# A change to a kernel

A Trainium2 kernel in raw Bass for eight cores. Each change is traced through the code before it is run; then its result is given, and at the end why.

## The inputs

From the reference program:

~~~python
kernel_name = 'mk_recurrent_d1_jaxref_1024_739be9'
~~~

The reference program's inputs, by name, type and shape, before any split over the cores:

~~~text
L0_attn_x: float32 [16, 4096, 1024]
L0_attn_time_decay: float32 [1024]
L0_attn_time_first: float32 [1024]
L0_attn_time_mix_k: float32 [1, 1, 1024]
L0_attn_time_mix_v: float32 [1, 1, 1024]
L0_attn_time_mix_r: float32 [1, 1, 1024]
L0_attn_Wk: float32 [1024, 1024]
L0_attn_Wv: float32 [1024, 1024]
L0_attn_Wr: float32 [1024, 1024]
L0_attn_Wo: float32 [1024, 1024]
L0_ffn_W_fc: float32 [4096, 1024]
L0_ffn_b_fc: float32 [4096]
L0_ffn_A_fc: float32 [16, 1024]
L0_ffn_B_fc: float32 [4096, 16]
L0_ffn_W_proj: float32 [1024, 4096]
L0_ffn_b_proj: float32 [1024]
L0_ffn_A_proj: float32 [16, 4096]
L0_ffn_B_proj: float32 [1024, 16]
~~~

## The kernel

This version passes the check below. Parts that the changes do not touch are left out, as marked.

~~~python
import numpy as np
import ml_dtypes
import concourse.bass as bass
import concourse.mybir as mybir
from concourse.bass_utils import run_bass_kernel_spmd
from contextlib import ExitStack
F32 = mybir.dt.float32
BF16 = mybir.dt.bfloat16
AF = mybir.ActivationFunctionType
ALU = mybir.AluOpType
AX = mybir.AxisListType
BF = ml_dtypes.bfloat16
C = 1024
CB = 8
FF = 4096
FB = 32
R = 16
TC = 512
NCH = 16
NCORE = 8
ROWS = 2 * 4096
XW = TC + 2
NSLAB = 56
RING = 8
MAGIC = 12582912.0
CAP = float(2 ** 40)
A_LEN = 50
def use_mid(i):
    return A_LEN * i + (8 if i == 0 else 0)
def use_r(i, db):
    return A_LEN * i + db + (0 if i == 0 else 1)
def use_fc(i, fb):
    return A_LEN * i + 9 + fb
def use_mid2(i):
    return A_LEN * i + 41
def use_pj(i, g):
    return A_LEN * i + 42 + g
def slab_r(i, db):
    return NSLAB * i + db
def slab_fc(i, fb):
    return NSLAB * i + 8 + 6 * (fb // 4) + fb % 4 + (2 if i == 0 else 0)
def slab_k(i, db):
    return NSLAB * i + 8 + 6 * db + (0 if i == 0 else 4)
def slab_v(i, db):
    return slab_k(i, db) + 1
def is_cast(n):
    if n < NSLAB:
        return n < 8 or (n - 8) % 6 < 2
    return n < NSLAB + 8 or (n < 2 * NSLAB and (n - NSLAB - 8) % 6 >= 4)
def is_rounded(n):
    return n < NSLAB and not is_cast(n)
def is_kept(n):
    return is_rounded(n) or (n >= NSLAB and is_cast(n))
def landed(n):
    return 16 * sum(1 for m in range(n % RING, n + 1, RING)
                    if is_cast(m) == is_cast(n) and not is_rounded(m))
def kept(n):
    return 16 * sum(1 for m in range(n % RING, n, RING) if is_kept(m))
FC_REST = [fb for fb in range(FB) if fb % 4]
FC_AT = [24 + fb // 4 if fb % 4 == 0 else FC_REST.index(fb) for fb in range(FB)]
PJ_AT = [16, 17, 18, 19] + list(range(16)) + list(range(20, 32))
def build_nc():
    nc = bass.Bass("TRN2", target_bir_lowering=False,
                   dynamic_dma_scratch_size=2048)
    def din(name, shape, dt=F32):
        return nc.dram_tensor(name, shape, dt, kind="ExternalInput").ap()
    xd = din("xd", [ROWS, C])
    xt = din("xt", [NCH * C, TC])
    y = nc.dram_tensor("y", [ROWS, C], F32, kind="ExternalOutput").ap()
# ... lines 70 to 78 left out
    def scratch(name, shape):
        return nc.dram_tensor(name, shape, BF16, kind="Internal").ap()
    tok = nc.dram_tensor("tok", [4, TC], F32, kind="Internal").ap()
    wk_s = scratch("wk_s", [C, C]); wv_s = scratch("wv_s", [C, C])
    wr_s = scratch("wr_s", [C, C]); wfc_s = scratch("wfc_s", [FF, C])
    with ExitStack() as ctx:
        def sb(name, shape, dt=F32):
            return ctx.enter_context(nc.sbuf_tensor(name, shape, dt))
# ... lines 87 to 90 left out
        with nc.sbuf_tensor("first", [128, 2048], F32) as staged:
# ... lines 92 to 106 left out
        s_eyef = sb("s_eyef", [128, 128])
# ... lines 108 to 112 left out
        vw = sb("vw", [128, 8])
        pm = sb("pm", [128, 24])
        am = sb("am", [128, 2])
        scl = sb("scl", [128, 8])
        cst = sb("cst", [128, 2])
        st = sb("st", [128, 48])
        mv = sb("mv", [128, 8])
        rs = sb("rs", [128, 4])
        car = sb("car", [128, 24])
        bt = sb("bt", [128, 8])
        bh = sb("bh", [128, 24], BF16)
        with nc.sbuf_tensor("stg", [128, 32 * 1024], F32) as staged:
            stg = staged
        xld = sb("xld", [128, 2048])
        xnn = sb("xnn", [128, 4096], BF16)
        wo = sb("wo", [128, CB * 1024], BF16)
        wpj = sb("wpj", [128, FB * 1024], BF16)
        h = sb("h", [128, FB * 512], BF16)
        xres, gt = xg[:, 0:1536], xg[:, 1536:2560]
        terms_f = xr[:, :].bitcast(F32)
        e1, ab, ee = terms_f[:, 0:512], terms_f[:, 512:1536], terms_f[:, 1536:2048]
        xraw = xnn[:, :].bitcast(F32)
        def place(n, count=1):
            return stg[:, n * 1024:(n + count) * 1024]
        transit = xg[:, 0:2048]
# ... lines 138 to 140 left out
                    xv[:, :].bitcast(F32), terms_f, transit])
        PA = ctx.enter_context(nc.psum_tensor("PA", [128, 2048], F32))
        PK = ctx.enter_context(nc.psum_tensor("PK", [128, 1024], F32))
        PV = ctx.enter_context(nc.psum_tensor("PV", [128, 1024], F32))
        def sem(name):
            return ctx.enter_context(nc.semaphore("sem_" + name))
        pe_small = sem("pe_small"); pe_T = sem("pe_T")
        pe_mid = sem("pe_mid"); pe_w = sem("pe_w"); pe_fc = sem("pe_fc")
        pe_mid2 = sem("pe_mid2"); pe_pj = sem("pe_pj"); pe_o = sem("pe_o")
        a_A = sem("a_A"); a_T = sem("a_T"); a_ew = sem("a_ew"); a_q = sem("a_q"); a_fq = sem("a_fq")
        a_lv = sem("a_lv"); a_rs = sem("a_rs")
        a_a = sem("a_a"); a_b = sem("a_b"); a_e = sem("a_e")
        a_ln = sem("a_ln"); a_rd = sem("a_rd")
        v_const = sem("v_const"); v_vw = sem("v_vw")
        v_pm = sem("v_pm"); v_pmx = sem("v_pmx"); v_am = sem("v_am"); v_sc = sem("v_sc")
# ... lines 156 to 170 left out
        q_xt = [sem(f"q_xt{s}") for s in range(4)]
# ... lines 172 to 178 left out
        N_SMALL = 5
        ALONE = (3, 7, 11, 15)
        MOVED = {41: 1, 42: -1}
        def bank_a(n):
            if n >= A_LEN:
                n += MOVED.get(n % A_LEN, 0)
            return PA[:, (n % 4) * 512:(n % 4 + 1) * 512]
        def bank_k(db):
            return PK[:, (db % 2) * 512:(db % 2 + 1) * 512]
        def bank_v(db):
            return PV[:, (db % 2) * 512:(db % 2 + 1) * 512]
        def bank_t(tb):
            return bank_k(tb).bitcast(BF16)
        def slot(n):
            return ring[:, (n % RING) * 1024:(n % RING + 1) * 1024]
        tmk, tmv, tmr = vec[:, 16:24], vec[:, 24:32], vec[:, 32:40]
        xn3 = xn_ct[:, :].rearrange("p (cb t) -> p cb t", t=XW)
        ext3 = ext[:, :].rearrange("p (a t) -> p a t", t=513)
        car3 = car[:, :].rearrange("p (db a) -> p db a", a=3)
        mv3 = mv[:, :].rearrange("p (t two) -> p t two", two=2)
        oe, qe, pe_ = ext[:, 0:513], ext[:, 513:1026], ext[:, 1026:1539]
        with nc.Block() as block:
            @block.tensor
            def _(e):
                def open_a(n):
                    if n >= A_LEN and n % A_LEN in (41, 42, 45):
                        e.wait_ge(a_A, n - 3 + {41: 1, 42: -1, 45: 1}[n % A_LEN])
                    elif n >= 4:
                        e.wait_ge(a_A, n - 3)
                    return bank_a(n)
                def slab(n):
                    if is_rounded(n):
                        e.wait_ge(v_fq, 4 * ((n - 8) // 6) + (n - 8) % 6 - 1)
                    else:
                        e.wait_ge((q_cs if is_cast(n) else q_sl)[n % RING], landed(n))
                    return slot(n)
                def turn(c, tb):
                    e.wait_ge(v_xn, 4 * c + tb + 1)
                    if tb >= 2:
                        e.wait_ge(a_T, 4 * c + tb - 1)
                    elif c > 0:
                        e.wait_ge(v_e1, 8 * (c - 1) + 7 + tb)
                    for cb in range(CB):
                        t = e.transpose(bank_t(tb)[:, cb * 128:(cb + 1) * 128],
                                        xnn[:, tb * 1024 + cb * 128:
                                            tb * 1024 + (cb + 1) * 128], s_eyeb[:, :])
                    t.then_inc(pe_T, 1)
                def product(dst, w, rhs, width, off, done):
                    for cb in range(CB):
                        o = cb * width + off
                        t = e.matmul(dst, w[:, cb * 128:(cb + 1) * 128],
                                     rhs[:, o:o + 512], start=(cb == 0), stop=(cb == 7))
                    t.then_inc(done, 1)
                def middle(i):
                    p = open_a(use_mid(i))
                    for cb in range(CB):
                        if i == 1 and cb == 0:
                            e.wait_ge(a_T, 8)
                        if i > 1:
                            e.wait_ge(v_xt, 8 * (i - 2) + cb + 1)
                        o = cb * XW + 2
                        t = e.matmul(p, afc[:, cb * 128:(cb + 1) * 128],
                                     xn_ct[:, o:o + 512], start=(cb == 0), stop=(cb == 7))
                    t.then_inc(pe_mid, 1)
                def receive(i):
                    e.wait_ge(v_mr, 8 * (i + 1))
                    for db in range(8):
                        p = open_a(use_r(i, db))
                        product(p, slab(slab_r(i, db)), xr, 512, 0, pe_w)
                def key_value(i, db):
                    if db == 0:
                        e.wait_ge(v_mv, 8 * (i + 1))
                    if i == 0 and db == 1:
                        e.wait_ge(v_scale, 1)
                    if db >= 2 or i > 0:
                        e.wait_ge(v_e1, 8 * i + db - 1)
                    product(bank_k(db), slab(slab_k(i, db)), xk, 512, 0, pe_w)
                    if db >= 2:
                        e.wait_ge(v_bv, 8 * i + db - 1)
                    elif i > 0:
                        e.wait_ge(v_sg, 8 * (i - 1) + 7 + db)
                    product(bank_v(db), slab(slab_v(i, db)), xv, 512, 0, pe_w)
                def expand(i, db):
                    for fb in range(4 * db, 4 * db + 4):
                        p = open_a(use_fc(i, fb))
                        w = slab(slab_fc(i, fb))
                        for cb in range(CB):
                            o = cb * XW + 2
                            t = e.matmul(p, w[:, cb * 128:(cb + 1) * 128],
                                         xn_ct[:, o:o + 512], start=(cb == 0), stop=False)
                        t.then_inc(pe_w, 1)
                    if db == 0:
                        e.wait_ge(a_A, use_mid(i) + 1)
                    for j in range(4):
                        t = e.matmul(bank_a(use_fc(i, 4 * db + j)),
                                     bfc[32 * j:32 * j + 32, db * 128:(db + 1) * 128],
                                     mid[32 * j:32 * j + 32, :], start=False, stop=True,
                                     tile_position=(32 * j, 0))
                    t.then_inc(pe_fc, 1)
                def project(i, g):
                    tb, half = g // 2, g % 2
                    p = open_a(use_pj(i, g))
                    for fb in range(FB):
                        if g == 0 and fb >= 28:
                            e.wait_ge(a_A, use_fc(i, fb) + 1)
                        o = fb * 1024 + half * 512
                        e.matmul(p, h[:, fb * 512 + tb * 128:fb * 512 + (tb + 1) * 128],
                                 wpj[:, o:o + 512], start=(fb == 0), stop=False)
                def project_end(i, g):
# ... lines 288 to 292 left out
                    e.matmul(bank_a(use_pj(i, g)), mid2[:, tb * 128:(tb + 1) * 128],
                             bpj[:, half * 512:(half + 1) * 512],
                             start=False, stop=True).then_inc(pe_pj, 1)
                def project_first():
                    for g in range(3):
# ... lines 298 to 305 left out
                                     h[:, fb * 512 + tb * 128:fb * 512 + (tb + 1) * 128],
                                     wpj[:, o:o + 512], start=(fb == 0), stop=False)
                def magnitude(m):
                    if m == 1:
                        e.wait_ge(v_e1, 8)
                        e.wait_ge(v_bv, 8)
                    e.wait_ge(v_pmx, m + 1)
                    e.transpose(PK[0:1, 512:640], am[:, 0:1], s_eyef[:, :]
                                ).then_inc(pe_small, 1)
                    e.wait_ge(v_am, m + 1)
                    e.matmul(PV[:, 512:513], s_ones[:, :], am[0:1, 1:2],
                             start=True, stop=True).then_inc(pe_small, 1)
                def middle2(i):
                    p = open_a(use_mid2(i))
                    if i == 0:
                        e.wait_ge(a_A, use_fc(i, FB - 1) + 1)
                    for fb in range(FB):
                        j = fb % 4
                        t = e.matmul(p[32 * j:32 * j + 32, :], apj[:, fb * 32:(fb + 1) * 32],
                                     h[:, fb * 512:(fb + 1) * 512],
                                     start=(fb < 4), stop=(fb >= FB - 4),
                                     tile_position=(0, 32 * j))
                    t.then_inc(pe_mid2, 1)
# ... lines 329 to 371 left out
                for i in range(1, NCH):
                    middle(i)
                    receive(i)
                    for db in range(8):
                        expand(i, db)
                        key_value(i, db)
                    project(i, 0)
                    middle2(i)
                    project(i, 1)
                    project_end(i, 0)
                    project_end(i, 1)
                    output(i, 0)
                    output(i, 1)
# ... lines 385 to 389 left out
            def _(e):
                def tokens(c, tb):
                    if c == 0 and tb >= 2:
                        return first[:, (tb - 2) * 1024:(tb - 1) * 1024]
                    return xld[:, tb % 2 * 1024:(tb % 2 + 1) * 1024]
                def stats(c, tb):
                    m = 4 * c + tb
                    s = tb % 2
                    e.wait_ge(q_x[s], 16 * (m // 2 + 1))
                    if c > 0:
                        e.wait_ge(v_ag, m - 3)
                    for half in range(2):
                        e.bn_stats(st[:, tb * 12 + half * 6:tb * 12 + half * 6 + 6],
                                   tokens(c, tb)[:, half * 512:half * 512 + 512]
                                   ).then_inc(v_st, 1)
                    if c > 0:
                        if c <= 2:
                            e.wait_ge(v_xn, m - 3)
                        else:
                            e.wait_ge(q_tok, 32 * (c - 2))
                        e.wait_ge(a_lv, 2 * c - 2 + tb // 2 + 1)
                    e.wait_ge(v_st, 2 * m + 2)
                    e.bn_aggr(mv[:, 2 * tb:2 * tb + 2], st[:, tb * 12:tb * 12 + 12]
                              ).then_inc(v_ag, 1)
                def normalise(c, tb):
                    m = 4 * c + tb
                    e.wait_ge(a_rs, 2 * c + tb // 2 + 1)
                    e.wait_ge(v_ag, m + 1)
                    if c == 1:
                        e.wait_ge(v_fq, 6)
# ... lines 420 to 423 left out
                def previous(c):
                    if c % 8 == 0:
                        e.memset(xn3[:, :, 1:2], 0.0).then_inc(v_pv, 1)
                    else:
                        e.wait_ge(v_mv, 8 * c)
                        e.tensor_copy(xn3[:, :, 1:2], xn3[:, :, 513:514]
                                      ).then_inc(v_pv, 1)
                def spread(c, cb):
                    k = 8 * (c - 2) + cb
                    raw = xraw[:, cb % 4 * 512:(cb % 4 + 1) * 512]
                    e.wait_ge(q_xt[cb % 4], 16 * (2 * (c - 2) + cb // 4 + 1))
                    if cb == 0:
                        e.wait_ge(q_mb, 32 * (c - 1))
                        e.wait_ge(pe_fc, 8 * c)
                        e.wait_ge(v_pv, c + 1)
                    e.tensor_tensor(raw, raw, mb[:, :], ALU.subtract).then_inc(v_xs, 1)
                    e.wait_ge(v_xs, k + 1)
                    e.tensor_tensor(xn_ct[:, cb * XW + 2:cb * XW + 514], raw, rb[:, :],
                                    ALU.mult).then_inc(v_xt, 1)
                def mix(c, cb):
                    k = 8 * c + cb
                    o = cb * XW
                    now, ago = xn_ct[:, o + 2:o + 514], xn_ct[:, o + 1:o + 513]
                    d = num if cb % 2 == 0 else den
                    if c > 1:
                        e.wait_ge(v_xt, 8 * (c - 2) + cb + 1)
                    elif cb == 0:
                        e.wait_ge(a_T, 4 * (c + 1))
                    if cb == 0:
                        e.wait_ge(v_pv, c + 1)
                        if c > 0:
                            e.wait_ge(v_rw, 8 * c)
                        if c == 1:
                            e.wait_ge(v_qd, 16)
                    if k >= 2:
                        e.wait_ge(v_mv, k - 1)
                    e.tensor_tensor(d[:, :], now, ago, ALU.subtract).then_inc(v_d, 1)
                    e.wait_ge(v_d, k + 1)
                    e.scalar_tensor_tensor(xr[:, cb * 512:(cb + 1) * 512], d[:, :],
                                           tmr[:, cb:cb + 1], ago, ALU.mult, ALU.add
                                           ).then_inc(v_mr, 1)
                    e.scalar_tensor_tensor(xk[:, cb * 512:(cb + 1) * 512], d[:, :],
                                           tmk[:, cb:cb + 1], ago, ALU.mult, ALU.add
                                           ).then_inc(v_mk, 1)
                    e.scalar_tensor_tensor(xv[:, cb * 512:(cb + 1) * 512], d[:, :],
                                           tmv[:, cb:cb + 1], ago, ALU.mult, ALU.add
                                           ).then_inc(v_mv, 1)
                def wkv_front(i, db):
                    k = 8 * i + db
                    if k > 0:
                        e.wait_ge(v_num, k)
                        e.wait_ge(v_co, k)
                    if db == 0:
                        e.wait_ge(v_car, i // 8 + 1)
                    e.tensor_copy(ext3[:, :, 0:1], car3[:, db:db + 1, :].rearrange(
                        "p one a -> p a one")).then_inc(v_ci, 1)
                    e.wait_ge(v_ci, k + 1)
                    e.wait_ge(pe_w, slab_k(i, db) + 1)
                    if i % 8 == 0:
                        e.tensor_scalar(oe[:, 0:1], bank_k(db)[:, 0:1],
                                        vec[:, 8 + db:9 + db], None, ALU.add
                                        ).then_inc(v_o0, 1)
                        e.wait_ge(v_o0, 8 * (i // 8) + db + 1)
                    e.tensor_tensor_scan(oe[:, 1:513], vw[:, db:db + 1].broadcast_to([128, 512]),
                                         bank_k(db), oe[:, 0:1], ALU.add, ALU.max
                                         ).then_inc(v_o, 1)
                    e.wait_ge(v_o, k + 1)
                    e.tensor_tensor(e1[:, :], bank_k(db), oe[:, 0:512], ALU.subtract
                                    ).then_inc(v_e1, 1)
                def wkv_back(i, db):
                    k = 8 * i + db
                    e.wait_ge(a_b, k + 1)
                    e.tensor_scalar(ab[:, :], ab[:, :], 1.0, None, ALU.min
                                    ).then_inc(v_ab, 1)
                    e.wait_ge(v_ab, k + 1)
                    e.tensor_tensor_scan(qe[:, 1:513], ab[:, 0:512], ab[:, 512:1024],
                                         qe[:, 0:1], ALU.mult, ALU.add).then_inc(v_q, 1)
                    e.wait_ge(a_e, k + 1)
                    e.wait_ge(pe_w, slab_v(i, db) + 1)
                    if db > 0:
                        e.wait_ge(v_rw, k)
                    e.scalar_tensor_tensor(num[:, :], ee[:, :], CAP, bank_v(db),
                                           ALU.min, ALU.mult).then_inc(v_n1, 1)
                    e.wait_ge(v_q, k + 1)
                    e.scalar_tensor_tensor(den[:, :], ee[:, :], CAP, qe[:, 0:512],
                                           ALU.min, ALU.add).then_inc(v_den, 1)
                    e.tensor_tensor(ab[:, 512:1024], ab[:, 512:1024], bank_v(db), ALU.mult
                                    ).then_inc(v_bv, 1)
                    e.wait_ge(v_bv, k + 1)
                    e.tensor_tensor_scan(pe_[:, 1:513], ab[:, 0:512], ab[:, 512:1024],
                                         pe_[:, 0:1], ALU.mult, ALU.add).then_inc(v_p, 1)
                    e.wait_ge(v_p, k + 1)
                    e.tensor_copy(car3[:, db:db + 1, :].rearrange("p one a -> p a one"),
                                  ext3[:, :, 512:513]).then_inc(v_co, 1)
                    e.wait_ge(v_n1, k + 1)
                    e.tensor_tensor(num[:, :], num[:, :], pe_[:, 0:512], ALU.add
                                    ).then_inc(v_num, 1)
                def wkv_tail(i, db):
                    k = 8 * i + db
                    e.wait_ge(a_rd, k + 1)
                    e.wait_ge(v_num, k + 1)
                    e.tensor_tensor(num[:, :], num[:, :], den[:, :], ALU.mult
                                    ).then_inc(v_t1, 1)
                    e.wait_ge(v_t1, k + 1)
                    e.wait_ge(a_A, use_r(i, db) + 1)
                    e.tensor_tensor(sr[:, db * 512:(db + 1) * 512], num[:, :],
                                    sr[:, db * 512:(db + 1) * 512], ALU.mult
                                    ).then_inc(v_rw, 1)
                def final(i, g):
                    n = 8 * i + g
                    s, gs = n % 3, g % 2
                    gate = gt[:, gs * 512:(gs + 1) * 512]
                    rest = xres[:, s * 512:(s + 1) * 512]
                    e.wait_ge(a_A, use_pj(i, g) + 1)
                    e.wait_ge(pe_o, n + 1)
                    e.tensor_tensor(gate, gate, bank_v(g), ALU.mult).then_inc(v_sg, 1)
                    e.wait_ge(v_sg, n + 1)
                    e.wait_ge(q_xr[s], 16 * (n // 3 + 1))
                    e.tensor_tensor(rest, rest, gate, ALU.add).then_inc(v_y, 1)
# ... lines 543 to 552 left out
                def largest(s, at, count):
                    e.tensor_reduce(pm[:, s:s + 1], place(at, count), AX.X, ALU.max,
                                    apply_absolute_value=True).then_inc(v_pm, 1)
                def largest_fc(s):
                    e.wait_ge(q_stg[s], 16)
                    largest(s, 4 * s, 4)
                def largest_proj(s):
                    e.wait_ge(q_pj[s - 1], 16)
                    if s == 1:
                        largest(13 + s, 4, 2)
                    else:
                        largest(13 + s, 3 * s, 3)
                def largest_transit(t):
                    e.wait_ge(q_tr, 16 * (t + 1))
                    e.tensor_reduce(pm[:, 8 + t:9 + t], transit, AX.X, ALU.max,
                                    apply_absolute_value=True).then_inc(v_tr, 1)
                def scale(m):
                    if m == 0:
                        e.wait_ge(v_pm, 8)
                        e.tensor_reduce(am[:, 0:1], pm[:, 0:8], AX.X, ALU.max
                                        ).then_inc(v_pmx, 1)
                    else:
                        e.wait_ge(v_pm, 15)
                        e.wait_ge(v_tr, 6)
                        e.wait_ge(pe_small, 2)
                        e.tensor_reduce(am[:, 0:1], pm[:, 8:21], AX.X, ALU.max
                                        ).then_inc(v_pmx, 1)
                    e.wait_ge(pe_small, 2 * m + 1)
                    e.tensor_reduce(am[0:1, 1:2], PK[0:1, 512:640], AX.X, ALU.max
                                    ).then_inc(v_am, 1)
                    e.wait_ge(pe_small, 2 * m + 2)
                    e.tensor_scalar(scl[:, 3 * m:3 * m + 1], PV[:, 512:513], 1.0 / 127.0,
                                    None, ALU.mult).then_inc(v_scale, 1)
                    e.wait_ge(v_scale, m + 1)
                    e.reciprocal(scl[:, 3 * m + 1:3 * m + 2], scl[:, 3 * m:3 * m + 1]
                                 ).then_inc(v_inv, 1)
                    e.wait_ge(v_inv, m + 1)
                    e.tensor_scalar(scl[:, 3 * m + 2:3 * m + 3],
                                    scl[:, 3 * m + 1:3 * m + 2], 2.0, None, ALU.mult
                                    ).then_inc(v_sc, 1)
                def round_fc(fb):
                    n = slab_fc(0, fb)
                    e.wait_ge(a_fq, fb + 1)
                    e.wait_ge(pe_w, n - RING + 1)
                    if kept(n) > 0:
                        e.wait_ge(q_st[n % RING], kept(n))
                    e.tensor_scalar(slot(n), place(FC_AT[fb]), MAGIC, 127.0,
                                    ALU.subtract, ALU.min).then_inc(v_fq, 1)
# ... lines 601 to 633 left out
                for s in range(8):
# ... lines 635 to 645 left out
                    if s == 6:
                        normalise(1, 2)
                        normalise(1, 3)
                    if s < 7:
                        for fb in range(4 * s + 4, 4 * s + 8):
                            round_fc(fb)
                    if s < 6:
                        largest_transit(s)
                    if s >= 2:
                        largest_proj(s - 1)
                    if s == 1:
                        stats(1, 0)
                        stats(1, 1)
                    if s == 4:
                        stats(1, 2)
                        stats(1, 3)
                wkv_tail(0, 7)
                largest_proj(7)
                scale(1)
                split_bias()
                for j in range(16):
                    round_proj(j)
                for g in range(8):
# ... lines 669 to 672 left out
                for i in range(1, NCH):
                    ahead = i + 1 < NCH
                    if i % 8 == 0:
                        e.wait_ge(v_co, 8 * i)
                        e.memset(car[:, :], 0.0).then_inc(v_car, 1)
                    if ahead:
                        stats(i + 1, 0)
                        stats(i + 1, 1)
                    for db in range(8):
                        wkv_front(i, db)
                        if db > 0:
                            wkv_tail(i, db - 1)
                        wkv_back(i, db)
                        if ahead and db == 1:
                            previous(i + 1)
                            stats(i + 1, 2)
                            stats(i + 1, 3)
                    wkv_tail(i, 7)
                    for g in range(8):
                        if ahead and g == 0:
                            for cb in range(4):
                                spread(i + 1, cb)
                                mix(i + 1, cb)
                        final(i, g)
                        if ahead and g in (1, 2):
                            for cb in (2 * g + 2, 2 * g + 3):
                                spread(i + 1, cb)
                                mix(i + 1, cb)
            @block.scalar
            def _(e):
                def deviation(c, pair):
                    lo = 2 * pair
                    e.wait_ge(v_ag, 4 * c + lo + 2)
                    if 0 < c <= 2:
                        e.wait_ge(v_xn, 4 * (c - 1) + lo + 2)
                    elif c > 2:
                        e.wait_ge(q_tok, 32 * (c - 2))
                    e.activation(out=rs[:, lo:lo + 2],
                                 in_=mv3[:, lo:lo + 2, 1:2].rearrange("p t one -> p (t one)"),
                                 func=AF.Ln, bias=cst[:, 0:1]).then_inc(a_lv, 1)
                    e.wait_ge(a_lv, 2 * c + pair + 1)
                    e.activation(out=rs[:, lo:lo + 2], in_=rs[:, lo:lo + 2], func=AF.Exp,
                                 scale=-0.5).then_inc(a_rs, 1)
                def turned(c, tb):
                    e.wait_ge(pe_T, 4 * c + tb + 1)
                    if tb == 0 and c > 0:
                        e.wait_ge(pe_fc, 8 * c)
                        e.wait_ge(v_pv, c + 1)
                    e.copy(xn3[:, :, 2 + tb * 128:2 + (tb + 1) * 128],
                           bank_t(tb).rearrange("p (cb t) -> p cb t", t=128)
                           ).then_inc(a_T, 1)
                def inverse(i, db):
                    k = 8 * i + db
                    e.wait_ge(v_den, k + 1)
                    e.activation(out=den[:, :], in_=den[:, :], func=AF.Ln
                                 ).then_inc(a_ln, 1)
                    e.wait_ge(a_ln, k + 1)
                    e.activation(out=den[:, :], in_=den[:, :], func=AF.Exp, scale=-1.0
                                 ).then_inc(a_rd, 1)
                def terms(i, db):
                    k = 8 * i + db
                    e.wait_ge(v_e1, k + 1)
                    e.activation(out=ab[:, 0:512], in_=e1[:, :], func=AF.Exp, scale=-1.0,
                                 bias=vw[:, db:db + 1]).then_inc(a_a, 1)
                    e.activation(out=ab[:, 512:1024], in_=e1[:, :], func=AF.Exp,
                                 bias=ew[:, db:db + 1]).then_inc(a_b, 1)
                    e.activation(out=ee[:, :], in_=e1[:, :], func=AF.Exp,
                                 bias=vec[:, 8 + db:9 + db]).then_inc(a_e, 1)
                def gate(i, g):
                    n = use_pj(i, g)
                    e.wait_ge(pe_pj, 8 * i + g + 1)
                    if 8 * i + g >= 2:
                        e.wait_ge(v_y, 8 * i + g - 1)
                    e.activation(out=gt[:, (g % 2) * 512:(g % 2 + 1) * 512], in_=bank_a(n),
                                 func=AF.Silu, scale=scl[:, 3:4]).then_inc(a_A, 1)
# ... lines 748 to 754 left out
                def sigmoid(i, db):
                    e.wait_ge(pe_w, slab_r(i, db) + 1)
                    if i > 0 and db == 0:
                        e.wait_ge(pe_o, 8 * i)
                    e.activation(out=sr[:, db * 512:(db + 1) * 512],
                                 in_=bank_a(use_r(i, db)), func=AF.Sigmoid
                                 ).then_inc(a_A, 1)
                def middle(i):
                    e.wait_ge(pe_mid, i + 1)
                    if i > 0:
                        e.wait_ge(pe_fc, 8 * i)
                    e.activation(out=mid[:, :], in_=bank_a(use_mid(i)),
                                 func=AF.Copy, scale=scl[:, 2:3]).then_inc(a_A, 1)
                def middle2(i):
                    e.wait_ge(pe_mid2, i + 1)
                    e.activation(out=mid2[:, :], in_=bank_a(use_mid2(i)), func=AF.Identity,
                                 scale=scl[:, 5:6], bias=s_ones3[:, 0:1]).then_inc(a_A, 1)
                def gelu(i, fb):
                    e.wait_ge(pe_fc, 8 * i + fb // 4 + 1)
                    if i > 0 and fb == 0:
                        e.wait_ge(pe_pj, 8 * i)
                    e.activation(out=h[:, fb * 512:(fb + 1) * 512],
                                 in_=bank_a(use_fc(i, fb)), func=AF.Gelu,
                                 scale=scl[:, 0:1], bias=vec[:, 40 + fb:41 + fb]
                                 ).then_inc(a_A, 1)
                def quotient_fc(fb):
                    part = place(FC_AT[fb])
                    e.activation(out=part, in_=part, func=AF.Identity, scale=scl[:, 1:2],
                                 bias=cst[:, 1:2]).then_inc(a_fq, 1)
                def stage_proj(s):
                    e.wait_ge(v_fq, 4 * s + 4)
                    at, count = (4, 2) if s == 1 else (3 * s, 3)
                    n = at - 4
                    e.dma_start(out=place(at, count).rearrange("p (i c) -> p i c", i=count),
                                in_=w_wpj[n * 128:(n + count) * 128, :].rearrange(
                                    "(i p) c -> p i c", p=128)).then_inc(q_pj[s - 1], 16)
                def pass_pair(t):
                    if t > 0:
                        e.wait_ge(v_tr, t)
                    n = 20 + 2 * t
                    e.dma_start(out=transit.rearrange("p (i c) -> p i c", i=2),
                                in_=w_wpj[n * 128:(n + 2) * 128, :].rearrange(
                                    "(i p) c -> p i c", p=128)).then_inc(q_tr, 16)
# ... lines 798 to 805 left out
                for fb in range(4, 8):
                    quotient_fc(fb)
                for db in range(8):
                    if db > 0:
                        inverse(0, db - 1)
                        terms(0, db)
                        stage_proj(db)
                        if db < 6:
                            pass_pair(db)
                    if db == 2 or db == 5:
                        deviation(1, db // 3)
                    for fb in range(4 * db, 4 * db + 4):
                        gelu(0, fb)
                    if db < 6:
                        for fb in range(4 * db + 8, 4 * db + 12):
                            quotient_fc(fb)
                for tb in range(4):
                    turned(1, tb)
                inverse(0, 7)
                e.wait_ge(v_sc, 2)
                e.wait_ge(v_rw, 8)
                for j in range(16):
                    if 10 <= j < 15:
                        e.wait_ge(q_rr[j - 10], 16)
                    if j not in ALONE:
# ... lines 831 to 853 left out
            def _(e):
                def cast_slab(n, src, row):
                    if n >= RING:
                        e.wait_ge(pe_w, n - RING + 1)
                    if kept(n) > 0:
                        e.wait_ge(q_st[n % RING], kept(n))
                    e.dma_start(out=slot(n), in_=src[row * 128:(row + 1) * 128, :]
                                ).then_inc(q_cs[n % RING], 16)
                def fetch_pair(j):
                    n = 2 * j
                    e.dma_start(out=pairs[j].rearrange("p (i c) -> p i c", i=2),
                                in_=w_wpj[n * 128:(n + 2) * 128, :].rearrange(
                                    "(i p) c -> p i c", p=128)).then_inc(q_rr[j - 10], 16)
# ... lines 867 to 876 left out
                for j in range(4):
                    e.dma_start(out=bfc[32 * j:32 * j + R, :],
                                in_=w_bfcB[R * j:R * (j + 1), :]).then_inc(q_a, 16)
                    e.dma_start(out=bpj[32 * j:32 * j + R, :], in_=w_bpjB[:, :]
                                ).then_inc(q_a, 16)
                for db in range(8):
                    cast_slab(slab_k(0, db), w_wk, db)
                    cast_slab(slab_v(0, db), w_wv, db)
                e.wait_ge(pe_w, slab_k(0, 7) + 1)
                fetch_pair(12)
                e.wait_ge(pe_w, slab_v(0, 7) + 1)
                fetch_pair(13)
                for s in range(4):
# ... lines 890 to 911 left out
                for db in range(8):
                    cast_slab(slab_k(1, db), w_wk, db)
                    cast_slab(slab_v(1, db), w_wv, db)
                e.wait_ge(pe_T, 8)
                for c in range(2, NCH):
                    t = tok[c % 2 * 2:c % 2 * 2 + 2, :]
                    e.wait_ge(v_ag, 4 * c + 4)
                    e.wait_ge(a_rs, 2 * c + 2)
                    e.dma_start(out=t[0:1, :].rearrange("one (t p) -> p (one t)", p=128),
                                in_=mv3[:, :, 0:1].rearrange("p t one -> p (t one)"),
                                allow_slow_non_contiguous=True).then_inc(q_tok, 16)
                    e.dma_start(out=t[1:2, :].rearrange("one (t p) -> p (one t)", p=128),
                                in_=rs[:, :], allow_slow_non_contiguous=True
                                ).then_inc(q_tok, 16)
                    e.wait_ge(q_tok, 32 * (c - 1))
                    if c > 2:
                        e.wait_ge(v_xt, 8 * (c - 2))
                    e.dma_start(out=mb[:, :], in_=t[0:1, :].broadcast_to([128, TC])
                                ).then_inc(q_mb, 16)
                    e.dma_start(out=rb[:, :], in_=t[1:2, :].broadcast_to([128, TC])
                                ).then_inc(q_mb, 16)
                    for cb in range(CB):
                        k = 8 * (c - 2) + cb
                        if k >= 4:
                            e.wait_ge(v_xt, k - 3)
                        r0 = c * C + cb * 128
                        e.dma_start(out=xraw[:, cb % 4 * 512:(cb % 4 + 1) * 512],
                                    in_=xt[r0:r0 + 128, :]).then_inc(q_xt[cb % 4], 16)
            @block.sync
            def _(e):
                def fetch_x(c, tb):
                    m = 4 * c + tb
                    s = tb % 2
                    room = xld[:, s * 1024:(s + 1) * 1024]
                    if c == 0 and tb >= 2:
                        room = first[:, s * 1024:(s + 1) * 1024]
                    elif m >= 10:
                        e.wait_ge(v_ag, m - 1)
                    elif m >= 2:
                        e.wait_ge(v_xn, m - 1)
                    if c == 1 and tb < 2:
                        e.wait_ge(v_fq, 3)
                    e.dma_start(out=room,
                                in_=xd[m * 128:(m + 1) * 128, :]).then_inc(q_x[s], 16)
                def fetch_slab(n, src, row):
                    e.wait_ge(pe_w, n - RING + 1)
                    if is_kept(n - RING):
                        e.wait_ge(q_st[n % RING], kept(n))
                    e.dma_start(out=slot(n), in_=src[row * 128:(row + 1) * 128, :]
                                ).then_inc(q_sl[n % RING], 16)
                def fetch_rest(n):
                    s, i, g = n % 3, n // 8, n % 8
                    if n >= 3:
                        e.wait_ge(q_y[s], 16 * (n // 3))
                    r0 = i * TC + (g // 2) * 128
                    e.dma_start(out=xres[:, s * 512:(s + 1) * 512],
                                in_=xd[r0:r0 + 128, (g % 2) * 512:(g % 2 + 1) * 512]
                                ).then_inc(q_xr[s], 16)
                def store(n):
                    s, i, g = n % 3, n // 8, n % 8
                    r0 = i * TC + (g // 2) * 128
                    e.wait_ge(v_y, n + 1)
                    e.dma_start(out=y[r0:r0 + 128, (g % 2) * 512:(g % 2 + 1) * 512],
                                in_=xres[:, s * 512:(s + 1) * 512]).then_inc(q_y[s], 16)
                def stage_fc(s):
                    e.dma_start(out=place(4 * s, 4).rearrange("p (i c) -> p i c", i=4),
                                in_=w_wfc[s * 512:(s + 1) * 512, :].rearrange(
                                    "(i p) c -> p i c", p=128)).then_inc(q_stg[s], 16)
                def keep_cast(n, dst, row):
                    e.wait_ge(q_cs[n % RING], landed(n))
                    e.dma_start(out=dst[row * 128:(row + 1) * 128, :], in_=slot(n)
                                ).then_inc(q_st[n % RING], 16)
                def keep_fc(fb):
                    n = slab_fc(0, fb)
                    e.wait_ge(v_fq, fb + 1)
                    e.dma_start(out=wfc_s[fb * 128:(fb + 1) * 128, :], in_=slot(n)
                                ).then_inc(q_st[n % RING], 16)
# ... lines 989 to 991 left out
                e.dma_start(out=s_eyeb[:, :], in_=eye_b[:, :]).then_inc(q_small, 16)
                e.dma_start(out=s_eyef[:, :], in_=eye_f[:, :]).then_inc(q_small, 16)
                e.dma_start(out=s_ones[:, :], in_=ones1[:, :]).then_inc(q_small, 16)
                e.dma_start(out=s_ones3[:, :], in_=ones3[:, :]).then_inc(q_small, 16)
                for s in range(1, 8):
                    stage_fc(s)
                e.wait_ge(v_xn, 4)
                e.wait_ge(pe_T, 4)
                stage_fc(0)
                for fb in range(4):
# ... lines 1002 to 1015 left out
                for n in range(3):
                    fetch_rest(n)
                for i in range(NCH):
                    if i == 1:
                        for s in range(RING):
                            e.wait_ge(q_st[s], kept(NSLAB + s))
                        for db in range(8):
                            keep_cast(slab_r(1, db), wr_s, db)
                    if i > 0:
                        for db in range(8):
                            for fb in range(4 * db, 4 * db + 4):
                                fetch_slab(slab_fc(i, fb), wfc_s, fb)
                            if i == 1:
                                if db > 0:
# ... lines 1030 to 1045 left out
                        if i + 1 < NCH:
                            for db in range(8):
                                fetch_slab(slab_r(i + 1, db), wr_s, db)
                    for g in range(8):
                        store(8 * i + g)
                        if 8 * i + g + 3 < 8 * NCH:
                            fetch_rest(8 * i + g + 3)
                for s in range(3):
                    e.wait_ge(q_y[s], 16 * len(range(s, 8 * NCH, 3)))
    return nc
_NC_CACHE = [None]
def kernel(L0_attn_x, L0_attn_time_decay, L0_attn_time_first, L0_attn_time_mix_k,
           L0_attn_time_mix_v, L0_attn_time_mix_r, L0_attn_Wk, L0_attn_Wv,
           L0_attn_Wr, L0_attn_Wo, L0_ffn_W_fc, L0_ffn_b_fc, L0_ffn_A_fc,
# ... lines 1060 to 1063 left out
    def cols(a):
        return f32(a).reshape(-1, 128).T
    def slabs(w):
        n = w.shape[0] // 128
        return np.ascontiguousarray(
            f32(w).reshape(n, 128, 8, 128).transpose(0, 3, 2, 1).reshape(n * 128, 1024))
    def blocks(w, order):
        return np.ascontiguousarray(w.reshape(-1, 128, C)[order].reshape(-1, C))
    def taps(a, width, at):
        n = a.shape[1] // 128
        t = f32(a).reshape(R, n, 128).transpose(2, 1, 0)
        out = np.zeros((128, n, width), dtype=np.float32)
        for c in at:
            out[:, :, c:c + R] = t
        return out.reshape(128, n * width)
# ... lines 1079 to 1116 left out
~~~

## The check

Each version is built for the chip and then run in the instruction-level simulator with its race detector on. The run must end, and the outputs must be finite and agree with the reference within bounds. A version can fail by a data race, a semaphore race, a deadlock, NaN or inf, wrong values, a read of memory that it has not written, or a refusal by the build. The simulator fills memory that was never written with NaN and refuses most reads of bytes that still belong to an earlier tile.

## Change 1, to the kernel above

~~~diff
--- before.py
+++ after.py
@@ -116,8 +116,8 @@
         scl = sb("scl", [128, 8])
         cst = sb("cst", [128, 2])
         st = sb("st", [128, 48])
-        mv = sb("mv", [128, 8])
-        rs = sb("rs", [128, 4])
+        mvr = sb("mvr", [128, 12])
+        mt = sb("mt", [12, 128])
         car = sb("car", [128, 24])
         bt = sb("bt", [128, 8])
         bh = sb("bh", [128, 24], BF16)
@@ -128,6 +128,7 @@
         wo = sb("wo", [128, CB * 1024], BF16)
         wpj = sb("wpj", [128, FB * 1024], BF16)
         h = sb("h", [128, FB * 512], BF16)
+        mv, rs = mvr[:, 0:8], mvr[:, 8:12]
         xres, gt = xg[:, 0:1536], xg[:, 1536:2560]
         terms_f = xr[:, :].bitcast(F32)
         e1, ab, ee = terms_f[:, 0:512], terms_f[:, 512:1536], terms_f[:, 1536:2048]
@@ -144,7 +145,7 @@
         PV = ctx.enter_context(nc.psum_tensor("PV", [128, 1024], F32))
         def sem(name):
             return ctx.enter_context(nc.semaphore("sem_" + name))
-        pe_small = sem("pe_small"); pe_T = sem("pe_T")
+        pe_small = sem("pe_small"); pe_ms = sem("pe_ms"); v_mt = sem("v_mt"); pe_T = sem("pe_T")
         pe_mid = sem("pe_mid"); pe_w = sem("pe_w"); pe_fc = sem("pe_fc")
         pe_mid2 = sem("pe_mid2"); pe_pj = sem("pe_pj"); pe_o = sem("pe_o")
         a_A = sem("a_A"); a_T = sem("a_T"); a_ew = sem("a_ew"); a_q = sem("a_q"); a_fq = sem("a_fq")
@@ -195,7 +196,7 @@
         xn3 = xn_ct[:, :].rearrange("p (cb t) -> p cb t", t=XW)
         ext3 = ext[:, :].rearrange("p (a t) -> p a t", t=513)
         car3 = car[:, :].rearrange("p (db a) -> p db a", a=3)
-        mv3 = mv[:, :].rearrange("p (t two) -> p t two", two=2)
+        mv3 = mv.rearrange("p (t two) -> p t two", two=2)
         oe, qe, pe_ = ext[:, 0:513], ext[:, 513:1026], ext[:, 1026:1539]
         with nc.Block() as block:
             @block.tensor
@@ -250,6 +251,8 @@
                         e.wait_ge(v_mv, 8 * (i + 1))
                     if i == 0 and db == 1:
                         e.wait_ge(v_scale, 1)
+                    if i >= 2 and db == 0:
+                        e.wait_ge(v_mt, i - 1)
                     if db >= 2 or i > 0:
                         e.wait_ge(v_e1, 8 * i + db - 1)
                     product(bank_k(db), slab(slab_k(i, db)), xk, 512, 0, pe_w)
@@ -375,6 +378,12 @@
                     for db in range(8):
                         expand(i, db)
                         key_value(i, db)
+                    if i + 1 < NCH:
+                        e.wait_ge(v_ag, 4 * i + 8)
+                        e.wait_ge(a_rs, 2 * i + 4)
+                        e.wait_ge(v_e1, 8 * i + 7)
+                        e.transpose(PK[0:12, 0:128], mvr[:, :], s_eyef[:, :]
+                                    ).then_inc(pe_ms, 1)
                     project(i, 0)
                     middle2(i)
                     project(i, 1)
@@ -406,7 +415,7 @@
                         if c <= 2:
                             e.wait_ge(v_xn, m - 3)
                         else:
-                            e.wait_ge(q_tok, 32 * (c - 2))
+                            e.wait_ge(pe_ms, c - 2)
                         e.wait_ge(a_lv, 2 * c - 2 + tb // 2 + 1)
                     e.wait_ge(v_st, 2 * m + 2)
                     e.bn_aggr(mv[:, 2 * tb:2 * tb + 2], st[:, tb * 12:tb * 12 + 12]
@@ -649,8 +658,6 @@
                     if s < 7:
                         for fb in range(4 * s + 4, 4 * s + 8):
                             round_fc(fb)
-                    if s < 6:
-                        largest_transit(s)
                     if s >= 2:
                         largest_proj(s - 1)
                     if s == 1:
@@ -659,6 +666,8 @@
                     if s == 4:
                         stats(1, 2)
                         stats(1, 3)
+                    if s < 6:
+                        largest_transit(s)
                 wkv_tail(0, 7)
                 largest_proj(7)
                 scale(1)
@@ -682,6 +691,11 @@
                         wkv_front(i, db)
                         if db > 0:
                             wkv_tail(i, db - 1)
+                        if ahead and db == 7:
+                            e.wait_ge(pe_ms, i)
+                            if i > 1:
+                                e.wait_ge(q_tok, 80 * (i - 1))
+                            e.tensor_copy(mt[:, :], PK[0:12, 0:128]).then_inc(v_mt, 1)
                         wkv_back(i, db)
                         if ahead and db == 1:
                             previous(i + 1)
@@ -690,14 +704,13 @@
                     wkv_tail(i, 7)
                     for g in range(8):
                         if ahead and g == 0:
-                            for cb in range(4):
+                            for cb in range(2):
                                 spread(i + 1, cb)
                                 mix(i + 1, cb)
                         final(i, g)
-                        if ahead and g in (1, 2):
-                            for cb in (2 * g + 2, 2 * g + 3):
-                                spread(i + 1, cb)
-                                mix(i + 1, cb)
+                        if ahead and 1 <= g <= 6:
+                            spread(i + 1, g + 1)
+                            mix(i + 1, g + 1)
             @block.scalar
             def _(e):
                 def deviation(c, pair):
@@ -706,7 +719,7 @@
                     if 0 < c <= 2:
                         e.wait_ge(v_xn, 4 * (c - 1) + lo + 2)
                     elif c > 2:
-                        e.wait_ge(q_tok, 32 * (c - 2))
+                        e.wait_ge(pe_ms, c - 2)
                     e.activation(out=rs[:, lo:lo + 2],
                                  in_=mv3[:, lo:lo + 2, 1:2].rearrange("p t one -> p (t one)"),
                                  func=AF.Ln, bias=cst[:, 0:1]).then_inc(a_lv, 1)
@@ -809,19 +822,19 @@
                     if db > 0:
                         inverse(0, db - 1)
                         terms(0, db)
-                        stage_proj(db)
                         if db < 6:
                             pass_pair(db)
+                        stage_proj(db)
                     if db == 2 or db == 5:
                         deviation(1, db // 3)
-                    for fb in range(4 * db, 4 * db + 4):
-                        gelu(0, fb)
                     if db < 6:
                         for fb in range(4 * db + 8, 4 * db + 12):
                             quotient_fc(fb)
+                    for fb in range(4 * db, 4 * db + 4):
+                        gelu(0, fb)
+                inverse(0, 7)
                 for tb in range(4):
                     turned(1, tb)
-                inverse(0, 7)
                 e.wait_ge(v_sc, 2)
                 e.wait_ge(v_rw, 8)
                 for j in range(16):
@@ -880,6 +893,8 @@
                     e.dma_start(out=bpj[32 * j:32 * j + R, :], in_=w_bpjB[:, :]
                                 ).then_inc(q_a, 16)
                 for db in range(8):
+                    if db == 1:
+                        e.wait_ge(v_pm, 8)
                     cast_slab(slab_k(0, db), w_wk, db)
                     cast_slab(slab_v(0, db), w_wv, db)
                 e.wait_ge(pe_w, slab_k(0, 7) + 1)
@@ -915,28 +930,30 @@
                 e.wait_ge(pe_T, 8)
                 for c in range(2, NCH):
                     t = tok[c % 2 * 2:c % 2 * 2 + 2, :]
-                    e.wait_ge(v_ag, 4 * c + 4)
-                    e.wait_ge(a_rs, 2 * c + 2)
-                    e.dma_start(out=t[0:1, :].rearrange("one (t p) -> p (one t)", p=128),
-                                in_=mv3[:, :, 0:1].rearrange("p t one -> p (t one)"),
-                                allow_slow_non_contiguous=True).then_inc(q_tok, 16)
-                    e.dma_start(out=t[1:2, :].rearrange("one (t p) -> p (one t)", p=128),
-                                in_=rs[:, :], allow_slow_non_contiguous=True
-                                ).then_inc(q_tok, 16)
-                    e.wait_ge(q_tok, 32 * (c - 1))
+                    def raw(cb):
+                        k = 8 * (c - 2) + cb
+                        if k >= 4:
+                            e.wait_ge(v_xt, k - 3)
+                        r0 = c * C + cb * 128
+                        e.dma_start(out=xraw[:, cb % 4 * 512:(cb % 4 + 1) * 512],
+                                    in_=xt[r0:r0 + 128, :]).then_inc(q_xt[cb % 4], 16)
+                    for cb in range(4):
+                        raw(cb)
+                    e.wait_ge(v_mt, c - 1)
+                    for n in range(4):
+                        e.dma_start(out=t[0:1, n * 128:(n + 1) * 128], in_=mt[2 * n:2 * n + 1, :]
+                                    ).then_inc(q_tok, 16)
+                    e.dma_start(out=t[1:2, :].rearrange("one (t p) -> (one t) p", p=128),
+                                in_=mt[8:12, :]).then_inc(q_tok, 16)
+                    e.wait_ge(q_tok, 80 * (c - 1))
                     if c > 2:
                         e.wait_ge(v_xt, 8 * (c - 2))
                     e.dma_start(out=mb[:, :], in_=t[0:1, :].broadcast_to([128, TC])
                                 ).then_inc(q_mb, 16)
                     e.dma_start(out=rb[:, :], in_=t[1:2, :].broadcast_to([128, TC])
                                 ).then_inc(q_mb, 16)
-                    for cb in range(CB):
-                        k = 8 * (c - 2) + cb
-                        if k >= 4:
-                            e.wait_ge(v_xt, k - 3)
-                        r0 = c * C + cb * 128
-                        e.dma_start(out=xraw[:, cb % 4 * 512:(cb % 4 + 1) * 512],
-                                    in_=xt[r0:r0 + 128, :]).then_inc(q_xt[cb % 4], 16)
+                    for cb in range(4, CB):
+                        raw(cb)
             @block.sync
             def _(e):
                 def fetch_x(c, tb):
@@ -1019,8 +1036,6 @@
                     if i == 1:
                         for s in range(RING):
                             e.wait_ge(q_st[s], kept(NSLAB + s))
-                        for db in range(8):
-                            keep_cast(slab_r(1, db), wr_s, db)
                     if i > 0:
                         for db in range(8):
                             for fb in range(4 * db, 4 * db + 4):
@@ -1050,6 +1065,9 @@
                         store(8 * i + g)
                         if 8 * i + g + 3 < 8 * NCH:
                             fetch_rest(8 * i + g + 3)
+                        if i == 0 and g >= 4:
+                            for db in (2 * g - 8, 2 * g - 7):
+                                keep_cast(slab_r(1, db), wr_s, db)
                 for s in range(3):
                     e.wait_ge(q_y[s], 16 * len(range(s, 8 * NCH, 3)))
     return nc
~~~

### Trace

**1. Hunks, in order.**
- Allocation: `mv` and `rs` become slices of `mvr` [128,12]; new `mt` [12,128], 512 B per partition; `mv3` is rebuilt from the slice.
- New semaphores `pe_ms` and `v_mt`.
- Tensor: `key_value(i,0)` gains a `v_mt` wait; after `key_value(i,7)` a transpose of `mvr` goes into `PK[0:12,0:128]`.
- Vector: `stats` waits on `pe_ms`; `largest_transit(s)` moves later in its step; a copy PK→`mt` at db 7; spread/mix pairs are redistributed over g.
- Scalar: `deviation` waits on `pe_ms`; `pass_pair` goes before `stage_proj`, `quotient_fc` before `gelu`, and `inverse(0,7)` before `turned(1,·)`.
- GpSimd: `v_pm` 8 wait before the second k/v cast; raw loads 0..3 first; five token DMAs from `mt`, `q_tok` in steps of 80.
- Sync: `keep_cast(slab_r(1,db))` moves into the stores of chunk 0.

**2. The new transpose.** The input is 128 x 12 fp32, the identity is `s_eyef` fp32, and the output is 12 x 128 fp32 in PSUM: the same form as `PK[0:1, 512:640], am[:, 0:1]`. Are the bytes written? Columns 0..7 come from `bn_aggr` (`v_ag` ≥ 4i+8), columns 8..11 from Exp (`a_rs` ≥ 2i+4). For i=1 these are 12 and 6, chunk 2 complete. PK bank 0 was last used by db 6; `v_e1` ≥ 8i+7 shows its readers finished. `key_value(i,7)` uses bank 1.

**3. The copy, and reuse of bank 0 and `mt`.** At i=1, `pe_ms` ≥ 1 and then `v_mt` becomes 1; `key_value(2,0)` waits `v_mt` ≥ 1 before refilling bank 0. Last trips: i=14 gives 14, and `key_value(15,0)` waits 14. `mt` at i=2 is overwritten after `q_tok` ≥ 80, all five DMAs of c=2. GpSimd cannot issue c=3's token DMAs before `v_mt` 2, so no other increment meets that wait. Middle trip i=8: `q_tok` ≥ 560 = 80·7, which agrees with c=8.

**4. Can vector hang at `pe_ms` ≥ i?** The transpose needs `v_e1` 8i+7 (front of db 6), `v_bv` 8i+6 through the V product of db 7 (back of db 5), and `a_rs` 2i+4. The first two precede the wait on vector. The scalar main loop that places `deviation(i+1,1)` is left out; nothing printed puts it after `inverse(i,7)`, so this stays unclosed but unsupported.

**5. Overwriting `mvr`.** `stats(c)` and `deviation(c)` for c>2 wait `pe_ms` ≥ c-2. For c=3 that is the transpose of i=1, which read chunk 2. For c=2 the `v_xn` waits remain. DRAM `tok` is double buffered by c%2, and the broadcasts of c-2 are covered by `v_mt` c-1, which lies after `spread` consumed `q_mb`.

**6. Token layout.** Rows 0,2,4,6 of `mt` are the means of tb 0..3, sent to `t[0:1, n*128:...]`. Rows 8..11 are the rstd values, sent as [4,128]. 5·16 = 80. Correct.

**7. Raw loads earlier.** For c=2 the first four write `xraw` = `xnn` after `pe_T` 8, so all transposes have read it. For c=3, cb=0: `v_xt` ≥ 5, slot 0's last user (2,4). The later loads wait 6, 7 and 8. `spread(2,4..7)` needs raw loads already issued after `q_mb`. No cycle.

**8. Spread redistribution.** cb 0,1 come before `final(i,0)`, then g=1..6 gives cb 2..7: all eight, in order. `spread` holds its chunk-wide waits at cb 0. `final(i,g)` depends on chunk i's projections, not on chunk i+1. Closed.

**9. Scalar step reordering.** `pass_pair(db)` waits `v_tr` ≥ db, vector step db-1. `quotient_fc(4db+8..)` touches places 24+db+2 and later FC_REST places; `gelu(0,4db..)` writes h at place 24+db, whose slab has been consumed (`pe_fc`). No overlap, and quotients have no new dependence.

**10. `inverse(0,7)` before `turned(1,·)`.** Which waits relied on the old order? `turned(1,3)` reads `bank_t(3)` = `bank_k(3)`, the whole of PK bank 1 (columns 512..1023). `magnitude(1)` on the tensor engine writes `PK[0:1, 512:640]`, the same bank and partition 0. Its printed waits are `v_e1` 8, `v_bv` 8 and `v_pmx` 2.

The old order gave `turned(1,0..3)` → `inverse(0,7)` → `a_rd` 8 → `wkv_tail(0,7)` → `largest_proj(7)` → `scale(1)` → `v_pmx` 2 → `magnitude(1)`. That chain covered the bank.

Now `a_rd` 8 comes before the first `turned(1,·)`. On vector, `wkv_tail(0,7)`, `largest_proj(7)` and `scale(1)` are printed contiguously, with waits on `a_rd`, `v_num`, `v_t1`, `a_A` of `use_r(0,7)`, `q_pj`, `v_pm`, `v_tr`, `pe_small`, `v_scale` and `v_inv`. None involves `a_T`; `stage_proj(7)`, behind `q_pj[6]`, was issued in scalar step 7, also before `turned`.

**11. Does tensor order rescue it?** Lines 329-371 are left out. Could `turn(1,·)` follow `magnitude(1)`? In the passing version `turned(1,·)` preceded `inverse(0,7)`, on which `v_pmx` 2 depends, so that order would have deadlocked; `turn(1,·)` is therefore before `magnitude(1)`. `turn(1,3)` waits `a_T` ≥ 6, covering `turned(1,0)` and `turned(1,1)` only. Nothing printed makes the tensor engine wait for `a_T` 8 until `middle(1)`, in the loop from i=1. Within chunk 0, a_A waits concern gelu and sigmoid, issued before `turned`. So the scalar read of PK bank 1 and the tensor write of its first partition are unordered. The Trainium skill's PSUM page says a TensorE write against a ScalarE access on one bank and quadrant is an unarbitrated collision. Only an unseen `a_T` wait could remove it.

**12. Casts held by `v_pm` 8.** Slabs k(0,0) and v(0,0) are issued before it, and `key_value(0,1)` already waits `v_scale` 1, which follows `v_pm` 8. No cycle.

**13. `keep_cast` moved.** Could its `q_st` increments satisfy the later `kept(NSLAB+s)` wait? `keep_cast(56+db)` first waits `q_cs` landed, and that cast waited `q_st` ≥ `kept(n)`, so the older stores have landed. Ordered.

**14. Space.** 48 B of `mv`/`rs` stays 48 B; `mt` adds 512 B. The total cannot be formed from the printed lines.

**15. Weighing.** The token path through `mt` is closed by `v_mt`, `pe_ms` and `q_tok`. The fault met first is expected in chunk 0's tail: `turned(1,3)` reading PK bank 1 against `magnitude(1)` writing it, after the reorder removed their only printed ordering. A possible hang from the unseen scalar loop or a space refusal ranks below. The forecast is a data race.

Verdict before the run: it fails with a data race (chance of passing: 14 in 100).

### Result

The version failed with a data race.

~~~text
PsumBankConflict: PSUM bank conflict (core 0): PE WRITE(PK) and the earlier Activation READ(PK) both use PSUM bank 5, partitions 0-31, and nothing orders them: the earlier instruction is Activation instruction #143 and engine PE is only synchronized with Activation instructions through #141.
Prior Instruction I-23359 : ACT TensorCopy out=[dt.bfloat16@xn_ct_set+386:[[4112, 128], [514, 8], [1, 128]]] in=[dt.bfloat16@PK_set+1024:[[2048, 128], [1, 1024]]]  update:S[sem_a_T]++1
Current Instruction I-764 :  PE Matmult out=[dt.float32@PK_set+512:[[1024, 1], [1, 128]]] in=[dt.float32@s_eyef_set:[[128, 128], [1, 128]], dt.float32@am_set:[[2, 128], [1, 1]]] start_tensor_calc=True stop_tensor_calc=True is_transpose=True tile_size=(128, 32) tile_position=(0, 0)  update:S[sem_pe_small]++1
~~~

## Trying a fix

Steps 10 and 11 found it. Activation #143, the read from PK offset 1024 in bf16, is `turned(1, 3)`; I-764 on PE is the `am` transpose in `magnitude(1)`. PE knows Activation only through #141, likely `turned(1, 1)` by `a_T` 6. The repair must supply `a_T` 8.

~~~diff
--- before.py
+++ after.py
@@ -311,4 +311,5 @@
                 def magnitude(m):
                     if m == 1:
+                        e.wait_ge(a_T, 8)
                         e.wait_ge(v_e1, 8)
                         e.wait_ge(v_bv, 8)
~~~

Count 8 on `a_T` is the end of `turned(1, 3)`, so both PK reads precede the transpose and the vector read that follows it. The early `inverse(0, 7)` stays. The wait hangs only if `turn(1, 3)` came after `magnitude(1)`, which the old order excludes. The `mt` handshake, the moved `keep_cast` and the `xraw` loads recount as ordered. The remaining risk is a second fault that rests on left-out lines. Chance of passing: 83 in 100.

The patched version passed the check.

The run confirms that `a_T` 8 orders the pair and brings neither a hang nor a second fault; the patched version was not run on a chip. It cures the fault and keeps every reorder. Its cost is that `magnitude(1)`, and what follows it on the tensor queue, waits for the chunk 1 copies. "The wait hangs only if" is too narrow: `turned(1, 0)` also waits `pe_fc` 8 and `v_pv` 2, which the old order likewise puts before `magnitude(1)`. That `turn(1, 3)` comes first is inferred around left-out lines.

## Why change 1 failed

The Trainium skill's PSUM page gives the deciding rule: TensorE and ScalarE on one bank and quadrant at once collide without arbitration, and a colliding read mostly returns wrong data. Before the change, `inverse(0,7)` followed the copies on the in-order scalar queue, so `v_pmx` 2 implied them. A chip is exposed whenever the two overlap, and an early write could also replace partition 0's data; not run there.

The trace in hindsight. The forecast was right. Step 10 decided it, with the count of `a_T` ≥ 6 in step 11; the message confirms both.

Step 11 is false at "a_A waits concern gelu and sigmoid, issued before `turned`": `middle`, `middle2` and `gate` also increment `a_A`. The places of `middle2(0)` and `gate(0,·)` are not printed, but both read columns of `scl` that `scale(1)` writes, so a wait for them ahead of `magnitude(1)` would hang and could not order the pair. "Only an unseen `a_T` wait could remove it" is too narrow: an unseen wait for another engine's increment that itself follows `a_T` 8 would order the pair as well. Scalar work issued after `turned(1,3)` could not, because the next scalar line waits `v_sc` 2, which needs `magnitude(1)`.

Step 11's other argument, placing `turn(1,·)` before `magnitude(1)`, worked around left-out tensor lines; the patched version bears it out, since its new wait would hang in the other order. Step 4 rested on the left-out scalar loop.

The patched version keeps the token path and all the reorders, so the possible hang and the space refusal ranked below in step 15 are absent there.

To carry over. When work is reordered on one engine's in-order queue, check each semaphore increment that moves ahead of other work for waits elsewhere that used it to imply that work was done, including before another engine's write to the same PSUM bank.
